# A change to a kernel

A Trainium2 kernel in Tile for eight cores. Each change is traced through the code before it is run; then its result is given, and at the end why.

## The inputs

From the reference program:

~~~python
kernel_name = 'mk_decoder_preln_d1_seqx_r4_a5c9f9'
~~~

The reference program's inputs, by name, type and shape, before any split over the cores:

~~~text
x: bfloat16 [16, 256, 256]
ctx_1024: bfloat16 [16, 256, 256]
L0_attn_w_qkv: bfloat16 [256, 768]
L0_attn_w_out: bfloat16 [256, 256]
L0_attn_b_out: bfloat16 [256]
L0_xattn_ln_media_w: bfloat16 [256]
L0_xattn_ln_media_b: bfloat16 [256]
L0_xattn_ln_lat_w: bfloat16 [256]
L0_xattn_ln_lat_b: bfloat16 [256]
L0_xattn_Wq: bfloat16 [256, 512]
L0_xattn_Wk: bfloat16 [256, 512]
L0_xattn_Wv: bfloat16 [256, 512]
L0_xattn_Wout: bfloat16 [512, 256]
L0_ffn_Wm: bfloat16 [256, 256]
L0_ffn_bm: bfloat16 [256]
L0_ffn_expert_emb: bfloat16 [32, 16]
L0_ffn_W1: bfloat16 [16, 32, 128]
L0_ffn_b1: bfloat16 [16, 128]
L0_ffn_W2: bfloat16 [16, 128, 32]
L0_ffn_b2: bfloat16 [16, 32]
L0_ffn_Wo: bfloat16 [256, 256]
L0_ffn_bo: bfloat16 [256]
~~~

## The kernel

This version passes the check below.

~~~python
import contextlib
import itertools
import numpy as np
from concourse import bass, mybir
from concourse.kernels.custom_comms.operand import DstId, remote_transfer
from concourse.libnrt import (
    TRN2_NUM_CORES_PER_NODE as NODE,
    PhysicalAddress,
    get_dma_mask_from_physical,
    logical_to_physical_core_id,
)
BF = mybir.dt.bfloat16
F32 = mybir.dt.float32
ALU = mybir.AluOpType
ACTF = mybir.ActivationFunctionType
AX = mybir.AxisListType
EPS = 1e-5
RMAX = 1.0e18
RMIN = 1.0e-18
def input_shard_spec():
    sh = (("core_a", "core_b", "hbm"), None, None)
    return {"x": sh, "ctx_1024": sh}
def _const_arrays():
    eye = np.ascontiguousarray((np.eye(128, dtype=np.float32).view(np.uint32) >> 16).astype(np.uint16))
    theta = (1.0 / 10000.0 ** (np.arange(0, 16, 2, dtype=np.float32) / np.float32(16))).astype(np.float32)
    ang = np.outer(np.concatenate([np.arange(j, 256, 2) for j in range(2)]).astype(np.float32), theta)
    d = np.arange(128) % 16
    cf = np.zeros((128, 82), np.float32)
    cf[:, 0:64] = eye.view(np.float32)
    cf[:, 64:80] = -1e-6 * np.arange(16)
    for y in range(2):
        cf[:, 80 + y] = np.arange(128) // 16 % 2 == y
    rt = np.zeros((128, 2, 256), np.float32)
    rt[:, 0] = np.cos(ang).T[d % 8]
    rt[:, 1] = np.sin(ang).T[d % 8] * np.where(d < 8, -1.0, 1.0)[:, None]
    return cf, rt
def kernel(tc, ins, outs):
    nc = tc.nc
    cf_a, rt_a = _const_arrays()
    cf_d = nc.inline_tensor(cf_a, name="cftab")
    rt_d = nc.inline_tensor(rt_a, name="rttab")
    with contextlib.ExitStack() as es:
        pool = lambda n, b, **k: es.enter_context(tc.tile_pool(name=n, bufs=b, **k))
        cp = pool("const", 1)
        wp = pool("work", 2)
        rp = pool("res", 2)
        big = pool("big", 2, space=bass.MemoryType.PSUM)
        mmp = pool("mm", 2, space=bass.MemoryType.PSUM)
        def ps(g, shape, dt=F32):
            t = mmp.tile([128, 512], F32, name=f"mm{g}", tag=f"mm{g}")
            ap = t[:]
            if dt == BF:
                ap = ap.bitcast(BF)
            n = int(np.prod(shape[1:]))
            ap = ap[:, 0:n]
            if len(shape) == 3:
                ap = ap.rearrange("p (a b) -> p a b", a=shape[1])
            elif len(shape) == 4:
                ap = ap.rearrange("p (a b c) -> p a b c", a=shape[1], b=shape[2])
            return ap
        def bg():
            return big.tile([128, 2, 512], F32, name="bgt", tag="bgt")
        def mm(out, l, r, start=True, stop=True):
            nc.tensor.matmul(out, l, r, start=start, stop=stop)
        def wload(name, src, shape, q=None):
            t = cp.tile(shape, BF, name=name)
            (q or nc.sync).dma_start(out=t[:], in_=src)
            return t
        cf = cp.tile([128, 82], F32, name="cf")
        rt = cp.tile([128, 2, 256], F32, name="rt")
        x_sb = [wload("x0", ins["x"][0].rearrange("(p j) d -> p j d", j=2), [128, 2, 256])]
        nc.scalar.dma_start(out=cf[:], in_=cf_d[:])
        wqkv = cp.tile([128, 2, 768], BF, name="wqkv")
        for a, e in ((0, 512), (512, 768)):
            nc.scalar.dma_start(out=wqkv[:, :, a:e], in_=ins["L0_attn_w_qkv"].rearrange("(c p) n -> p c n", p=128)[:, :, a:e])
        x_sb.append(wload("x1i", ins["x"][1].rearrange("(p j) d -> p j d", j=2), [128, 2, 256]))
        nc.sync.dma_start(out=rt[:], in_=rt_d[:])
        c_sb = [wload(f"c{b}", ins["ctx_1024"][b].rearrange("(p j) d -> p j d", j=2), [128, 2, 256]) for b in range(2)]
        ident = cf[:, 0:64].bitcast(BF)
        nhalf = cp.tile([128, 2], F32, name="nhalf")
        nc.gpsimd.memset(nhalf[:], -0.5)
        warm = cp.tile([128, 2], F32, name="warm")
        nc.scalar.activation(warm[:], nhalf[:], ACTF.Exp)
        zero = cp.tile([128, 512], BF, name="zero")
        nc.vector.memset(zero[:].bitcast(F32), 0.0)
        vec = cp.tile([128, 128], BF, name="vec")
        nc.gpsimd.memset(vec[:].bitcast(F32), 0.0)
        wout = wload("wout", ins["L0_attn_w_out"].rearrange("(c p) n -> p c n", p=128), [128, 2, 256], nc.scalar)
        bout = wload("bout", ins["L0_attn_b_out"][:].unsqueeze(0), [1, 256], nc.scalar)
        for i, n in enumerate(["L0_xattn_ln_media_w", "L0_xattn_ln_media_b", "L0_xattn_ln_lat_w", "L0_xattn_ln_lat_b", "L0_ffn_bm"]):
            nc.sync.dma_start(out=vec[2 * i:2 * i + 2, :], in_=ins[n].rearrange("(c p) -> c p", p=128))
        nc.sync.dma_start(out=vec[10:26, :], in_=ins["L0_ffn_b1"][:, :])
        wk = wload("wk", ins["L0_xattn_Wk"].rearrange("(c p) n -> p c n", p=128), [128, 2, 512])
        wv = wload("wv", ins["L0_xattn_Wv"].rearrange("(c p) n -> p c n", p=128), [128, 2, 512])
        wq = wload("wq", ins["L0_xattn_Wq"].rearrange("(c p) n -> p c n", p=128), [128, 2, 512])
        wo2 = wload("wo2", ins["L0_xattn_Wout"].rearrange("(c p) n -> p c n", p=128), [128, 4, 256])
        wm = wload("wm", ins["L0_ffn_Wm"].rearrange("(c p) n -> p c n", p=128), [128, 2, 256])
        w1 = cp.tile([128, 16, 128], BF, name="w1")
        w2 = cp.tile([128, 16, 32], BF, name="w2")
        embD = cp.tile([128, 64], BF, name="embD")
        b2bd = cp.tile([128, 256], BF, name="b2bd")
        def load_ffn():
            nc.gpsimd.memset(embD[:].bitcast(F32), 0.0)
            nc.gpsimd.memset(b2bd[:].bitcast(F32), 0.0)
            for a in range(4):
                nc.sync.dma_start(out=embD[32 * a:32 * a + 32, 16 * a:16 * a + 16], in_=ins["L0_ffn_expert_emb"][:, :])
            for a in range(4):
                nc.sync.dma_start(out=w1[32 * a:32 * a + 32], in_=ins["L0_ffn_W1"].rearrange("e d i -> d e i"))
            nc.sync.dma_start(out=w2[:], in_=ins["L0_ffn_W2"].rearrange("e i o -> i e o"))
            for h in range(8):
                nc.sync.dma_start(out=b2bd[16 * h:16 * h + 16, 32 * h:32 * h + 32], in_=ins["L0_ffn_b2"][:, :])
            for v in va_:
                nc.gpsimd.memset(v[:, :, :, 16:17], 1.0)
            for v in xv_:
                nc.gpsimd.memset(v[:, :, :, 64:65], 1.0)
            nc.gpsimd.memset(ones[:], 1.0)
            nc.gpsimd.memset(ones_r[:], 1.0)
        wo = cp.tile([128, 2, 256], BF, name="wo")
        bo = cp.tile([1, 256], BF, name="bo")
        va_ = [cp.tile([128, 2, 16, 17], BF, name=f"va{b}") for b in range(2)]
        xv_ = [cp.tile([128, 4, 8, 65], BF, name=f"xv{b}") for b in range(2)]
        RC = cp.tile([128, 2, 2, 24], F32, name="RC")
        ones = cp.tile([128, 1], BF, name="ones")
        ones_r = cp.tile([1, 128], BF, name="ones_r")
        vecT = cp.tile([128, 26], F32, name="vecT")
        b2T = cp.tile([128, 2, 128], BF, name="b2T")
        b2wo = cp.tile([128, 256], BF, name="b2wo")
        wr = cp.tile([128, 2, 512], BF, name="wr")
        for i in range(2):
            nc.scalar.copy(wr[:].rearrange("p c (h y d) -> p c h y d", y=2, d=8)[:, :, :, i, :], wqkv[:, :, 0:512].rearrange("p c (h y d) -> p c h y d", y=2, d=8)[:, :, :, 1 - i, :])
        def setup_x():
            pv = ps(0, [128, 128], BF)
            nc.tensor.transpose(pv, vec[:], ident)
            nc.vector.tensor_copy(vecT[:], pv[:, 0:26])
        def setup_ffn():
            nc.sync.dma_start(out=wo[:], in_=ins["L0_ffn_Wo"].rearrange("(c p) n -> p c n", p=128))
            nc.sync.dma_start(out=bo[:], in_=ins["L0_ffn_bo"][:].unsqueeze(0))
            pb = ps(1, [128, 2, 128], BF)
            for c in range(2):
                nc.tensor.transpose(pb[:, c], b2bd[:, 128 * c:128 * c + 128], ident)
            nc.vector.tensor_copy(b2T[:], pb)
            pw = ps(1, [128, 256])
            for c in range(2):
                mm(pw, b2T[:, c], wo[:, c, :], c == 0, c == 1)
            nc.vector.tensor_copy(b2wo[:], pw)
        def warm_up(n):
            t = ps(1, [128, 512])
            for _ in range(n):
                mm(t, zero[:, 0:128], zero[:])
        def stats(src, j, mv):
            st = wp.tile([128, 6], F32, name="st", tag="st", bufs=4)
            nc.vector.bn_stats(st[:], src)
            nc.vector.bn_aggr(mv[:, j, :], st[:])
        def ln_factor(mv, tag, double=False):
            ve = wp.tile([128, 2], F32, name="ve", tag="ve" + tag)
            nc.vector.tensor_scalar(ve[:], mv[:, :, 1], 1.0 + EPS if double else 1.0, EPS * EPS if double else EPS, op0=ALU.mult, op1=ALU.add)
            rs = wp.tile([128, 2], F32, name="rs", tag="rs" + tag)
            nc.gpsimd.tensor_tensor(rs[:], ve[:], nhalf[:, 0:2], op=ALU.pow)
            return mv, rs
        def ln_stats(src, tag):
            mv = wp.tile([128, 2, 2], F32, name="mv", tag="mv" + tag)
            for j in range(2):
                stats(src[:, j, :], j, mv)
            return ln_factor(mv, tag)
        def ln_apply(b, src, st):
            mv, rs = st
            xn = wp.tile([128, 2, 256], BF, name="xn", tag="xn")
            for j in range(2):
                nc.vector.tensor_scalar(xn[:, j, :], src[:, j, :], mv[:, j, 0:1], rs[:, j:j + 1], op0=ALU.subtract, op1=ALU.mult)
            pt = ps(b, [128, 2, 256], BF)
            for c in range(2):
                for j in range(2):
                    nc.tensor.transpose(pt[:, c, 128 * j:128 * j + 128], xn[:, j, 128 * c:128 * c + 128], ident)
            return pt
        def run(*gens):
            for g in gens:
                for _ in g:
                    pass
        S = [dict() for _ in range(2)]
        def attn_norm(b):
            pt = ln_apply(b, x_sb[b][:], S[b]["st"])
            xnT = wp.tile([128, 2, 256], BF, name="xnT", tag="xnT")
            nc.scalar.copy(xnT[:], pt)
            S[b].update(xnT=xnT, qk=cp.tile([128, 2, 2, 256], BF, name=f"qk{b}"), qT=cp.tile([128, 2, 2, 256], BF, name=f"qT{b}"))
        def attn_qk(b, c2):
            xnT = S[b]["xnT"]
            if (b, c2) == (0, 0):
                t = bg()
                parts = [(slice(0, 2), t[:])]
                outs_ = [t[:, i] for i in range(2)]
            else:
                parts = [(slice(i, i + 1), ps(b, [128, 1, 512])) for i in range(2)]
                outs_ = [p[1][:, 0] for p in parts]
            for i, t in enumerate(outs_):
                o = 256 * i + 128 * c2
                for c in range(2):
                    mm(t[:, 0:256], wqkv[:, c, o:o + 128], xnT[:, c, :], c == 0, c == 1)
                for c in range(2):
                    mm(t[:, 256:512], wr[:, c, o:o + 128], xnT[:, c, :], c == 0, c == 1)
            S[b]["qkp", c2] = parts
        def attn_rope(b, c2):
            qk, qT = S[b]["qk"], S[b]["qT"]
            t1 = wp.tile([128, 2, 256], BF, name="t1", tag="t1")
            t2 = wp.tile([128, 2, 256], BF, name="t2", tag="t2")
            for sl, t in S[b]["qkp", c2]:
                n = sl.stop - sl.start
                nc.vector.tensor_tensor(t1[:, sl], t[:, :, 0:256], rt[:, 0].unsqueeze(1).to_broadcast([128, n, 256]), op=ALU.mult)
                nc.vector.tensor_tensor(t2[:, sl], t[:, :, 256:512], rt[:, 1].unsqueeze(1).to_broadcast([128, n, 256]), op=ALU.mult)
            nc.vector.tensor_tensor(qk[:, c2], t1[:], t2[:], op=ALU.add)
            for y in range(2):
                nc.vector.tensor_scalar(qT[:, c2, y], qk[:, c2, 0], cf[:, 80 + y:81 + y], None, op0=ALU.mult)
        def attn_v(b):
            xnT = S[b]["xnT"]
            pvv = ps(b, [128, 2, 256])
            for j in range(2):
                for c in range(2):
                    mm(pvv[:, j], xnT[:, c, 128 * j:128 * j + 128], wqkv[:, c, 512:768], c == 0, c == 1)
            nc.vector.tensor_copy(va_[b][:, :, :, 0:16], pvv.rearrange("p j (h d) -> p j h d", d=16))
        def new_P():
            return wp.tile([128, 8192], BF, name="P", tag="P")
        def attn_scores(b):
            P = S[b]["P"] = new_P()
            qT, kT = S[b]["qT"], S[b]["qk"]
            for c in range(2):
                for r2 in range(2):
                    for kt in range(2):
                        t = bg()
                        for ri in range(2):
                            r = 2 * r2 + ri
                            mm(t[:, ri, :], kT[32 * r:32 * r + 32, c, 1, 128 * kt:128 * kt + 128], qT[32 * r:32 * r + 32, c].rearrange("p y t -> p (y t)"))
                        o = 4096 * kt + 2048 * c + 1024 * r2
                        nc.scalar.activation(P[:, o:o + 1024], t[:].rearrange("p r q -> p (r q)"), ACTF.Exp, scale=0.25)
                        yield
        def safe_block(b, s_ps, n, scale, dsts):
            nm = wp.tile([128, 1], F32, name="snm", tag="snm")
            nc.vector.tensor_reduce(nm[:], s_ps, axis=AX.X, op=ALU.max, negate=True)
            nc.vector.tensor_scalar(nm[:], nm[:], scale, None, op0=ALU.mult)
            e = wp.tile([128, 512], BF, name="sex", tag="sex", bufs=1)
            nc.scalar.activation(e[:, 0:n], s_ps, ACTF.Exp, bias=nm[:], scale=scale)
            pt = ps(b, [128, n], BF)
            for k in range(n // 128):
                nc.tensor.transpose(pt[:, 128 * k:128 * k + 128], e[:, 128 * k:128 * k + 128], ident)
            nc.vector.tensor_copy(dsts, pt.rearrange("p (k q) -> p k q", q=128))
        def attn_scores_safe(b):
            P = S[b]["P"] = new_P()
            qT, kT = S[b]["qT"], S[b]["qk"]
            Pv = P[:].rearrange("p (k h q) -> p k h q", k=2, h=16)
            for j in range(2):
                for h in range(16):
                    c, r, y = h // 8, (h // 2) % 4, h % 2
                    sp = ps(b, [128, 256])
                    mm(sp, qT[32 * r:32 * r + 32, c, y, 128 * j:128 * j + 128], kT[32 * r:32 * r + 32, c, 1, :])
                    safe_block(b, sp, 256, 0.25, Pv[:, :, h, 128 * j:128 * j + 128])
        def attn_out(b):
            s = S[b]
            va = va_[b]
            Pv = s["P"][:].rearrange("p (k h q) -> p k h q", k=2, h=16)
            x1 = s["x1"] = rp.tile([128, 2, 256], F32, name="x1", tag="x1")
            os_, oTs = [], []
            for j in range(2):
                po = ps(b, [128, 16, 17])
                for c in range(2):
                    for h in range(8 * c, 8 * c + 8):
                        for kt in range(2):
                            mm(po[:, h, :], Pv[:, kt, h, 128 * j:128 * j + 128], va[:, kt, h, :], kt == 0, kt == 1)
                    if c == 0:
                        yield
                rc = RC[:, b, j, 0:16]
                nc.vector.reciprocal(rc, po[:, :, 16])
                o = wp.tile([128, 16, 16], BF, name="o", tag="o", bufs=4)
                nc.vector.tensor_tensor(o[:], po[:, :, 0:16], rc.unsqueeze(2).to_broadcast([128, 16, 16]), op=ALU.mult)
                os_.append(o)
                yield
            for j in range(2):
                pt2 = ps(b, [128, 2, 128], BF)
                for c in range(2):
                    nc.tensor.transpose(pt2[:, c, :], os_[j][:].rearrange("p h d -> p (h d)")[:, 128 * c:128 * c + 128], ident)
                oT = wp.tile([128, 2, 128], BF, name="oT", tag="oT")
                nc.vector.tensor_copy(oT[:], pt2)
                oTs.append(oT)
                yield
            mv = s["zmv"] = wp.tile([128, 2, 2], F32, name="mv", tag="mvz")
            for j in range(2):
                py = ps(b, [128, 256])
                mm(py, ones_r[:], bout[:], True, False)
                for c in range(2):
                    mm(py, oTs[j][:, c, :], wout[:, c, :], False, c == 1)
                nc.vector.tensor_tensor(x1[:, j, :], py, x_sb[b][:, j, :], op=ALU.add)
                stats(x1[:, j, :], j, mv)
                yield
        def x_ctx(b):
            s = S[b]
            s["cst"] = ln_stats(c_sb[b][:], "c")
            kv = wp.tile([128, 2, 512], BF, name="kv", tag="kv")
            xk = wp.tile([128, 4, 512], BF, name="xk", tag="xk")
            s.update(kv=kv, xk=xk, xv=xv_[b])
            yield
            pt = ln_apply(b, c_sb[b][:], s["cst"])
            yield
            for c in range(2):
                nc.vector.tensor_scalar(kv[:, c, 0:256], pt[:, c, :], vecT[:, 0 + c:1 + c], vecT[:, 2 + c:3 + c], op0=ALU.mult, op1=ALU.add)
            yield
            for m2 in range(2):
                x_k(b, 0, m2)
                yield
            yield from x_v(b, 0)
        def x_k(b, half, m2):
            kv, xk = S[b]["kv"], S[b]["xk"]
            pk = ps(b, [128, 2, 256])
            for mi in range(2):
                m = 2 * m2 + mi
                for c in range(2):
                    mm(pk[:, mi, :], wk[:, c, 128 * m:128 * m + 128], kv[:, c, 256 * half:256 * half + 256], c == 0, c == 1)
            nc.vector.tensor_copy(xk[:, 2 * m2:2 * m2 + 2, 256 * half:256 * half + 256], pk)
        def x_v(b, half):
            kv, xv = S[b]["kv"], S[b]["xv"]
            for k2 in range(2):
                kt = 2 * half + k2
                pvv = ps(b, [128, 512])
                for c in range(2):
                    mm(pvv, kv[:, c, 128 * kt:128 * kt + 128], wv[:, c, :], c == 0, c == 1)
                nc.vector.tensor_copy(xv[:, kt, :, 0:64], pvv.rearrange("p (h d) -> p h d", d=64))
                yield
        def x_norm(b):
            s = S[b]
            st = ln_factor(s["zmv"], "z", True)
            yield
            pt = ln_apply(b, s["x1"][:], st)
            yield
            for c in range(2):
                nc.vector.tensor_scalar(s["kv"][:, c, 256:512], pt[:, c, :], vecT[:, 4 + c:5 + c], vecT[:, 6 + c:7 + c], op0=ALU.mult, op1=ALU.add)
            s["xq"] = wp.tile([128, 4, 256], BF, name="xq", tag="xq")
            yield
        def x_q(b, m2):
            kv, xq = S[b]["kv"], S[b]["xq"]
            pk = ps(b, [128, 2, 256])
            for mi in range(2):
                m = 2 * m2 + mi
                for c in range(2):
                    mm(pk[:, mi, :], wq[:, c, 128 * m:128 * m + 128], kv[:, c, 256:512], c == 0, c == 1)
            (nc.vector.tensor_copy if m2 else nc.scalar.copy)(xq[:, 2 * m2:2 * m2 + 2, :], pk)
        def x_scores(b, k2, m2):
            s = S[b]
            xk, xq = s["xk"], s["xq"]
            Pv = s["P"][:].rearrange("p (h k q) -> p h k q", h=8, k=4)
            for c in (2 * m2, 2 * m2 + 1):
                t = bg()
                for ki in range(2):
                    kt = 2 * k2 + ki
                    for r in range(2):
                        mm(t[:, r, 256 * ki:256 * ki + 256], xk[64 * r:64 * r + 64, c, 128 * kt:128 * kt + 128], xq[64 * r:64 * r + 64, c, :])
                nc.scalar.activation(Pv[:, 2 * c:2 * c + 2, 2 * k2:2 * k2 + 2, :].rearrange("p r k q -> p r (k q)"), t[:], ACTF.Exp, scale=0.125)
                yield
        def x_scores_safe(b):
            s = S[b]
            xk, xq = s["xk"], s["xq"]
            Pv = s["P"][:].rearrange("p (h k q) -> p h k q", h=8, k=4)
            for j in range(2):
                for h in range(8):
                    rows = slice(64 * (h % 2), 64 * (h % 2) + 64)
                    sp = ps(b, [128, 512])
                    mm(sp, xq[rows, h // 2, 128 * j:128 * j + 128], xk[rows, h // 2, :])
                    safe_block(b, sp, 512, 0.125, Pv[:, h, :, 128 * j:128 * j + 128])
        def x_out(b):
            s = S[b]
            xv, x1 = s["xv"], s["x1"]
            Pv = s["P"][:].rearrange("p (h k q) -> p h k q", h=8, k=4)
            x2 = s["x2"]
            o2 = [wp.tile([128, 8, 64], BF, name="xo", tag="xo", bufs=4) for _ in range(2)]
            for hh in range(2):
                for j in range(2):
                    po = ps(b, [128, 4, 65])
                    for h4 in range(4):
                        h = 4 * hh + h4
                        for kt in range(4):
                            mm(po[:, h4, :], Pv[:, h, kt, 128 * j:128 * j + 128], xv[:, kt, h, :], kt == 0, kt == 3)
                        if h4 == 1:
                            yield
                    rc = RC[:, b, j, 16 + 4 * hh:20 + 4 * hh]
                    nc.vector.reciprocal(rc, po[:, :, 64])
                    nc.vector.tensor_tensor(o2[j][:, 4 * hh:4 * hh + 4, :], po[:, :, 0:64], rc.unsqueeze(2).to_broadcast([128, 4, 64]), op=ALU.mult)
                    yield
            oTs = []
            for j in range(2):
                pt2 = ps(b, [128, 4, 128], BF)
                for c in range(4):
                    nc.tensor.transpose(pt2[:, c, :], o2[j][:].rearrange("p h d -> p (h d)")[:, 128 * c:128 * c + 128], ident)
                oT = wp.tile([128, 4, 128], BF, name="xoT", tag="xoT")
                nc.vector.tensor_copy(oT[:], pt2)
                oTs.append(oT)
                yield
            mv = s["fmv"] = wp.tile([128, 2, 2], F32, name="mv", tag="mvf")
            for j in range(2):
                py = ps(b, [128, 256])
                for c in range(4):
                    mm(py, oTs[j][:, c, :], wo2[:, c, :], c == 0, c == 3)
                nc.vector.tensor_tensor(x2[:, j, :], py, x1[:, j, :], op=ALU.add)
                stats(x2[:, j, :], j, mv)
                yield
        def bad_flag():
            rcf = RC[:].rearrange("p b j h -> p (b j h)")
            fx = wp.tile([128, 2], F32, name="fmx", tag="fmx")
            nc.vector.tensor_reduce(fx[:, 0:1], rcf, axis=AX.X, op=ALU.max)
            nc.vector.tensor_reduce(fx[:, 1:2], rcf, axis=AX.X, op=ALU.min)
            g1 = wp.tile([128, 1], F32, name="fg1", tag="fg1")
            nc.vector.tensor_scalar(g1[:], fx[:, 0:1], RMAX, None, op0=ALU.is_le)
            nc.vector.scalar_tensor_tensor(good[:], fx[:, 1:2].to_broadcast([128, 32]), RMIN, g1[:].to_broadcast([128, 32]), op0=ALU.is_ge, op1=ALU.mult)
            with tc.collective(replica_groups=[list(range(8))], shared_outs=[goods[:]], sems=1) as cc:
                inc = cc.remote_dma_broadcast_einops(goods[:], good[:], remote_sem=cc.sems[0], repeat="R p f -> S p R f")
                cc.wait_inc(cc.sems[0], inc, acquire=[goods[:]])
            pf = ps(1, [128, 256])
            mm(pf[0:1, :], ones[:], goods[:].rearrange("p r f -> p (r f)"))
            ft = wp.tile([1, 1], F32, name="fft", tag="fft")
            nc.vector.tensor_reduce(ft[:], pf[0:1, :], axis=AX.X, op=ALU.add)
            fl = wp.tile([1, 1], mybir.dt.int32, name="ffl", tag="ffl")
            nc.vector.tensor_scalar(fl[:], ft[:], 128.0 * 256 - 0.5, None, op0=ALU.is_lt)
            return fl
        def rexp(x, tmp):
            nc.scalar.activation(x, x, ACTF.Tanh, scale=0.5)
            nc.vector.tensor_scalar(tmp, x, -1.0, 1.0, op0=ALU.mult, op1=ALU.add)
            nc.vector.reciprocal(tmp, tmp)
            nc.vector.scalar_tensor_tensor(x, x, 1.0, tmp, op0=ALU.add, op1=ALU.mult)
        def ffn_pre(b):
            s = S[b]
            st = ln_factor(s["fmv"], "f")
            yield
            pt = ln_apply(b, s["x2"][:], st)
            fT = wp.tile([128, 2, 256], BF, name="fT", tag="fT")
            nc.vector.tensor_copy(fT[:], pt)
            yield
            ph = ps(b, [128, 2, 256])
            for c2 in range(2):
                for c in range(2):
                    mm(ph[:, c2], wm[:, c, 128 * c2:128 * c2 + 128], fT[:, c, :], c == 0, c == 1)
            for c2 in range(2):
                nc.vector.tensor_scalar(s["hT"][:, c2, :], ph[:, c2], vecT[:, 8 + c2:9 + c2], None, op0=ALU.add)
            yield
        def ffn_route(b):
            s = S[b]
            hT, wd = s["hT"], s["wd"]
            pl = ps(b, [128, 16, 16])
            for j in range(2):
                for c in range(2):
                    mm(pl[:, 8 * j + 4 * c:8 * j + 4 * c + 4, :].rearrange("p h e -> p (h e)"), hT[:, c, 128 * j:128 * j + 128], embD[:])
            B3 = [128, 16, 16]
            f32 = lambda n, shape: wp.tile(shape, F32, name=n, tag=n)
            L, Lm, E, Et = (f32(n, B3) for n in ("L", "Lm", "E", "Et"))
            mx, sm, rs = f32("mx", [128, 2, 16]), f32("sm", [128, 16]), f32("rsm", [128, 16])
            wide = lambda a: a.unsqueeze(2).to_broadcast(B3)
            nc.vector.tensor_tensor(L[:], pl, cf[:, 64:80].unsqueeze(1).to_broadcast(B3), op=ALU.add)
            nc.vector.tensor_reduce(mx[:, 0], L[:], axis=AX.X, op=ALU.max)
            nc.gpsimd.tensor_tensor(E[:], L[:], wide(mx[:, 0]), op=ALU.subtract)
            nc.vector.tensor_tensor(Lm[:], L[:], wide(mx[:, 0]), op=ALU.is_equal)
            nc.vector.scalar_tensor_tensor(Lm[:], Lm[:], -3.0e38, L[:], op0=ALU.mult, op1=ALU.add)
            nc.vector.tensor_reduce(mx[:, 1], Lm[:], axis=AX.X, op=ALU.max)
            nc.vector.tensor_tensor(Lm[:], L[:], wide(mx[:, 1]), op=ALU.is_ge)
            rexp(E[:], Et[:])
            nc.vector.tensor_reduce(sm[:], E[:], axis=AX.X, op=ALU.add)
            nc.vector.reciprocal(rs[:], sm[:])
            nc.vector.tensor_tensor(Lm[:], Lm[:], E[:], op=ALU.mult)
            nc.vector.tensor_tensor(wd[:].rearrange("p g h e -> p (g h) e"), Lm[:], wide(rs[:]), op=ALU.mult)
            pu = ps(b, [128, 2, 128], BF)
            for j in range(2):
                nc.tensor.transpose(pu[:, j], wd[:, 2 * j:2 * j + 2].rearrange("p g h e -> p (g h e)"), ident)
            nc.vector.tensor_copy(s["wdT"][:], pu)
        def ffn(b):
            s = S[b]
            hT, wd, cmb = s["hT"], s["wd"], s["cmb"]
            for q in range(2):
                acc = wp.tile([128, 2, 4, 32], F32, name="acc", tag="acc")
                for g in range(4):
                    y = [ps(b, [128, 4, 4, 32]) for _ in range(2)]
                    for ei in range(4):
                        e = 4 * g + ei
                        t = bg()
                        for r in range(2):
                            hp = 2 * q + r
                            mm(t[:, r, :], w1[32 * hp:32 * hp + 32, e, :], hT[32 * hp:32 * hp + 32].rearrange("p c t -> p (c t)"))
                        hm = wp.tile([128, 2, 2, 256], BF, name="hm", tag="hm", bufs=6)
                        nc.scalar.activation(hm[:].rearrange("p r c t -> p r (c t)"), t[:], ACTF.Gelu, bias=vecT[:, 10 + e:11 + e])
                        for r in range(2):
                            for j in range(2):
                                for c in range(2):
                                    mm(y[r][:, 2 * j + c, ei, :], hm[:, r, c, 128 * j:128 * j + 128], w2[:, e, :])
                    Ym = wp.tile([128, 2, 4, 4, 32], BF, name="Ym", tag="Ym")
                    for r in range(2):
                        nc.vector.tensor_tensor(Ym[:, r], y[r], wd[:, :, 2 * q + r, 4 * g:4 * g + 4].unsqueeze(3).to_broadcast([128, 4, 4, 32]), op=ALU.mult)
                    y1 = wp.tile([128, 2, 4, 2, 32], BF, name="y1", tag="y1")
                    Yv, yv = Ym[:].rearrange("p r g e o -> p (r g) e o"), y1[:].rearrange("p r g e o -> p (r g) e o")
                    nc.vector.tensor_tensor(yv, Yv[:, :, 0:2], Yv[:, :, 2:4], op=ALU.add)
                    av = acc[:].rearrange("p r g o -> p (r g) o")
                    if g == 0:
                        nc.vector.tensor_tensor(av, yv[:, :, 0], yv[:, :, 1], op=ALU.add)
                        continue
                    y2 = wp.tile([128, 2, 4, 32], F32, name="y2", tag="y2")
                    nc.vector.tensor_tensor(y2[:].rearrange("p r g o -> p (r g) o"), yv[:, :, 0], yv[:, :, 1], op=ALU.add)
                    if g < 3:
                        nc.vector.tensor_tensor(acc[:], acc[:], y2[:], op=ALU.add)
                    else:
                        nc.vector.tensor_tensor(cmb[:, :, 2 * q:2 * q + 2, :].rearrange("p g r o -> p r g o"), acc[:], y2[:], op=ALU.add)
        def ffn_tail(b):
            s = S[b]
            cmb, wdT, x2, ot = s["cmb"], s["wdT"], s["x2"], s["ot"]
            cTs = []
            for j in range(2):
                pc = ps(b, [128, 2, 128], BF)
                for c in range(2):
                    nc.tensor.transpose(pc[:, c, :], cmb[:, 2 * j + c].rearrange("p h o -> p (h o)"), ident)
                cT = wp.tile([128, 2, 128], BF, name="cT", tag="cT", bufs=4)
                nc.vector.tensor_copy(cT[:], pc)
                cTs.append(cT)
            for j in range(2):
                pf = ps(b, [128, 256])
                mm(pf, ones_r[:], bo[:], True, False)
                mm(pf, wdT[:, j], b2wo[:], False, False)
                for c in range(2):
                    mm(pf, cTs[j][:, c, :], wo[:, c, :], False, c == 1)
                nc.vector.tensor_tensor(ot[:, j, :], pf, x2[:, j, :], op=ALU.add)
        every = cp.tile([128, 2, 7, 2, 256], BF, name="every")
        again = nc.dram_tensor("again", [2, 7, 128, 512], BF, kind="Internal")
        good = cp.tile([128, 32], BF, name="good")
        goods = cp.tile([128, 8, 32], BF, name="goods")
        outv = outs[0].rearrange("(r b) (p j) d -> b j p r d", b=2, j=2)
        def arms():
            for arm in tc.SwitchCoreId([mybir.EngineType.Pool, mybir.EngineType.SP], n=2 * NODE):
                phys = [logical_to_physical_core_id(arm.logical % NODE - arm.logical % 8 + r, arm.node_id_4 & 1, trn_type="TRN2") for r in range(8)]
                rank = arm.logical % 8
                assert phys[rank] == arm.pa.phys
                yield rank, phys, [get_dma_mask_from_physical(p, phys[0]) for p in phys]
        def to_root(cc, rank, phys, masks, sem, src, dst):
            pa = PhysicalAddress.from_phys(phys[0])
            cc.remote_dma_fused([remote_transfer(
                dst_ids=[DstId(rid=pa.rid, pnc=pa.pnc)], dma_engine_mask=masks[rank], remote_sem=sem.sem, src=src, dst=dst)])
        def gather(cc, b):
            ot = S[b]["ot"]
            for j in range(2):
                (nc.scalar if b else nc.sync).dma_start(out=outv[b, j, :, 0, :], in_=ot[:, j])
            for rank, phys, masks in arms():
                if rank:
                    for j in range(2):
                        to_root(cc, rank, phys, masks, cc.sems[2 * b + j], ot[:, j], every[:, b, rank - 1, j])
                else:
                    if b == 0:
                        cc.wait_entry_barrier(synchronizes=[every[:], again[:]])
                    n = sum(bin(m).count("1") for m in masks[1:])
                    for j in range(2):
                        cc.wait_inc(cc.sems[2 * b + j], n, acquire=[every[:, b, :, j]])
                        nc.sync.dma_start(out=outv[b, j, :, 1:8, :], in_=every[:, b, :, j])
        def gather_again(cc):
            for b in range(2):
                for j in range(2):
                    nc.sync.dma_start(out=outv[b, j, :, 0, :], in_=S[b]["ot"][:, j])
            for rank, phys, masks in arms():
                if rank:
                    for b in range(2):
                        to_root(cc, rank, phys, masks, cc.sems[4], S[b]["ot"][:].rearrange("p j d -> p (j d)"), again[b, rank - 1])
                else:
                    cc.wait_inc(cc.sems[4], 2 * sum(bin(m).count("1") for m in masks[1:]), acquire=[again[:]])
                    for b in range(2):
                        nc.sync.dma_start(out=outs[0].rearrange("(r b) (p j) d -> b r p (j d)", b=2, j=2)[b, 1:8], in_=again[b])
        for b in range(2):
            S[b].update(
                ot=cp.tile([128, 2, 256], BF, name=f"ot{b}"),
                x2=cp.tile([128, 2, 256], F32, name=f"x2_{b}"),
                hT=cp.tile([128, 2, 256], BF, name=f"hT{b}"),
                wd=cp.tile([128, 4, 4, 16], BF, name=f"wd{b}"),
                wdT=cp.tile([128, 2, 128], BF, name=f"wdT{b}"),
                cmb=cp.tile([128, 4, 4, 32], BF, name=f"cmb{b}"),
            )
        load_ffn()
        A, X, C, O, Z, V, U, F = ({} for _ in range(8))
        for b in range(2):
            A[b], C[b], O[b], Z[b], U[b], F[b] = attn_scores(b), x_ctx(b), attn_out(b), x_norm(b), x_out(b), ffn_pre(b)
            X[b] = itertools.chain(*(x_scores(b, k2, m2) for m2 in range(2) for k2 in range(2)))
            V[b] = x_v(b, 1)
        def go(*steps):
            for g in steps:
                next(g, None)
        with tc.manual_schedule():
            warm_up(10)
            for b in range(2):
                S[b]["st"] = ln_stats(x_sb[b][:], "a")
            attn_norm(0)
            attn_qk(0, 0)
            attn_norm(1)
            go(C[0], C[1])
            attn_qk(0, 1)
            attn_rope(0, 0)
            attn_qk(1, 0)
            go(A[0], A[0])
            attn_rope(0, 1)
            go(A[0], A[0])
            setup_x()
            go(C[0])
            attn_rope(1, 0)
            go(A[0])
            attn_v(0)
            go(A[0])
            attn_qk(1, 1)
            go(C[0], A[0], C[0], A[0], C[0])
            attn_rope(1, 1)
            go(A[1], C[0], A[1], O[0], A[1], O[0], O[0], A[1], O[0])
            go(C[0], A[1], O[0], O[0], A[1], O[0], O[0])
            attn_v(1)
            go(A[1], Z[0], A[1], C[1], Z[0], C[1])
            go(O[1], Z[0], O[1])
            S[0]["P"] = new_P()
            x_q(0, 0)
            x_k(0, 1, 0)
            go(X[0], X[0], O[1])
            x_q(0, 1)
            go(X[0], O[1], X[0])
            x_k(0, 1, 1)
            go(O[1], X[0], O[1], V[0], X[0], O[1], O[1], V[0], X[0], Z[1])
            go(C[1], X[0], C[1], Z[1], C[1], Z[1], U[0], U[0])
            S[1]["P"] = new_P()
            x_q(1, 0)
            x_k(1, 1, 0)
            go(X[1], C[1], U[0], X[1], U[0])
            x_q(1, 1)
            go(X[1], U[0], X[1], U[0])
            x_k(1, 1, 1)
            go(X[1], U[0], U[0], X[1], V[1], U[0], U[0], X[1], V[1], U[0], U[0], X[1], F[0], F[0], F[0])
        for g in (A, X, C, O, Z, V):
            run(*g.values())
        run(U[0], F[0])
        ffn_route(0)
        ffn(0)
        run(U[1], F[1])
        setup_ffn()
        ffn_route(1)
        fl = bad_flag()
        with tc.collective(replica_groups=[list(range(8))], shared_outs=[every[:], again[:]], sems=5) as cc:
            for b in range(2):
                if b:
                    ffn(b)
                ffn_tail(b)
                gather(cc, b)
            bad = nc.values_load(fl[:], min_val=0, max_val=1, skip_runtime_bounds_check_because="the flag is a comparison's result")
            with tc.If(bad != 0, preferred_fallthrough_block=False):
                for b in range(2):
                    attn_scores_safe(b)
                    run(attn_out(b), x_norm(b))
                    S[b]["P"] = new_P()
                    for m2 in range(2):
                        x_q(b, m2)
                        x_k(b, 1, m2)
                    x_scores_safe(b)
                    run(x_v(b, 1), x_out(b), ffn_pre(b))
                    ffn_route(b)
                    ffn(b)
                    ffn_tail(b)
                gather_again(cc)
~~~

## The check

Each version is built for the chip and then run in the instruction-level simulator with its race detector on. The run must end, and the outputs must be finite and agree with the reference within bounds. A version can fail by a data race, a semaphore race, a deadlock, NaN or inf, wrong values, a read of memory that it has not written, or a refusal by the build. The simulator fills memory that was never written with NaN and refuses most reads of bytes that still belong to an earlier tile. Tile gives a tile its slot at its first write; tiles of one tag take their slots in the order in which the code first writes them, while other ready work may be reordered; a deadlock over slots is found when the kernel is built. The race detector takes semaphore waits and drains, with what follows from them, as order. Queue order serves between TensorE's matmuls and transposes, except in the row-tile case below; on another engine it does not order a compute instruction's write after an earlier compute instruction's read, whatever the distance. It also counts as data races, when nothing orders them, two engines on one PSUM bank and 32-partition quadrant, reads included; two matmuls from different row tiles of one tiling mode into one bank and quadrant; and two Pool instructions in which different Q7 cores both read or both write the same 16 partitions, the cores being counted from each operand's start partition. A wait on an engine's compute instruction covers its earlier compute instructions. Most reads of SBUF or PSUM bytes last written under another tensor's name are refused, padding included.

## Change 1, to the kernel above

~~~diff
--- before.py
+++ after.py
@@ -95,7 +95,7 @@
         wq = wload("wq", ins["L0_xattn_Wq"].rearrange("(c p) n -> p c n", p=128), [128, 2, 512])
         wo2 = wload("wo2", ins["L0_xattn_Wout"].rearrange("(c p) n -> p c n", p=128), [128, 4, 256])
         wm = wload("wm", ins["L0_ffn_Wm"].rearrange("(c p) n -> p c n", p=128), [128, 2, 256])
-        w1 = cp.tile([128, 16, 128], BF, name="w1")
+        w1 = cp.tile([128, 4, 16, 128], BF, name="w1")
         w2 = cp.tile([128, 16, 32], BF, name="w2")
         embD = cp.tile([128, 64], BF, name="embD")
         b2bd = cp.tile([128, 256], BF, name="b2bd")
@@ -105,10 +105,12 @@
             for a in range(4):
                 nc.sync.dma_start(out=embD[32 * a:32 * a + 32, 16 * a:16 * a + 16], in_=ins["L0_ffn_expert_emb"][:, :])
             for a in range(4):
-                nc.sync.dma_start(out=w1[32 * a:32 * a + 32], in_=ins["L0_ffn_W1"].rearrange("e d i -> d e i"))
+                nc.sync.dma_start(out=w1[32 * a:32 * a + 32, a], in_=ins["L0_ffn_W1"].rearrange("e d i -> d e i"))
             nc.sync.dma_start(out=w2[:], in_=ins["L0_ffn_W2"].rearrange("e i o -> i e o"))
             for h in range(8):
                 nc.sync.dma_start(out=b2bd[16 * h:16 * h + 16, 32 * h:32 * h + 32], in_=ins["L0_ffn_b2"][:, :])
+            for a in range(4):
+                nc.gpsimd.memset(w1[:, a].rearrange("p e i -> p (e i)").bitcast(F32), 0.0)
             for v in va_:
                 nc.gpsimd.memset(v[:, :, :, 16:17], 1.0)
             for v in xv_:
@@ -197,7 +199,8 @@
                     mm(t[:, 0:256], wqkv[:, c, o:o + 128], xnT[:, c, :], c == 0, c == 1)
                 for c in range(2):
                     mm(t[:, 256:512], wr[:, c, o:o + 128], xnT[:, c, :], c == 0, c == 1)
-            S[b]["qkp", c2] = parts
+                S[b]["qkp", c2] = parts
+                yield
         def attn_rope(b, c2):
             qk, qT = S[b]["qk"], S[b]["qT"]
             t1 = wp.tile([128, 2, 256], BF, name="t1", tag="t1")
@@ -225,6 +228,7 @@
                 for r2 in range(2):
                     for kt in range(2):
                         t = bg()
+                        mm(t[:, 0, :], zero[:, 0:128], zero[:])
                         for ri in range(2):
                             r = 2 * r2 + ri
                             mm(t[:, ri, :], kT[32 * r:32 * r + 32, c, 1, 128 * kt:128 * kt + 128], qT[32 * r:32 * r + 32, c].rearrange("p y t -> p (y t)"))
@@ -288,38 +292,38 @@
                 nc.vector.tensor_tensor(x1[:, j, :], py, x_sb[b][:, j, :], op=ALU.add)
                 stats(x1[:, j, :], j, mv)
                 yield
-        def x_ctx(b):
+        def x_ctx(b, g):
             s = S[b]
             s["cst"] = ln_stats(c_sb[b][:], "c")
             kv = wp.tile([128, 2, 512], BF, name="kv", tag="kv")
             xk = wp.tile([128, 4, 512], BF, name="xk", tag="xk")
             s.update(kv=kv, xk=xk, xv=xv_[b])
             yield
-            pt = ln_apply(b, c_sb[b][:], s["cst"])
+            pt = ln_apply(g, c_sb[b][:], s["cst"])
             yield
             for c in range(2):
                 nc.vector.tensor_scalar(kv[:, c, 0:256], pt[:, c, :], vecT[:, 0 + c:1 + c], vecT[:, 2 + c:3 + c], op0=ALU.mult, op1=ALU.add)
             yield
             for m2 in range(2):
-                x_k(b, 0, m2)
-                yield
-            yield from x_v(b, 0)
-        def x_k(b, half, m2):
+                x_k(b, 0, m2, 1)
+                yield
+            yield from x_v(b, 0, 1)
+        def x_k(b, half, m2, g=None, act=False):
             kv, xk = S[b]["kv"], S[b]["xk"]
-            pk = ps(b, [128, 2, 256])
+            pk = ps(b if g is None else g, [128, 2, 256])
             for mi in range(2):
                 m = 2 * m2 + mi
                 for c in range(2):
                     mm(pk[:, mi, :], wk[:, c, 128 * m:128 * m + 128], kv[:, c, 256 * half:256 * half + 256], c == 0, c == 1)
-            nc.vector.tensor_copy(xk[:, 2 * m2:2 * m2 + 2, 256 * half:256 * half + 256], pk)
-        def x_v(b, half):
+            (nc.scalar.copy if act else nc.vector.tensor_copy)(xk[:, 2 * m2:2 * m2 + 2, 256 * half:256 * half + 256], pk)
+        def x_v(b, half, g=None, act=False):
             kv, xv = S[b]["kv"], S[b]["xv"]
             for k2 in range(2):
                 kt = 2 * half + k2
-                pvv = ps(b, [128, 512])
+                pvv = ps(b if g is None else g, [128, 512])
                 for c in range(2):
                     mm(pvv, kv[:, c, 128 * kt:128 * kt + 128], wv[:, c, :], c == 0, c == 1)
-                nc.vector.tensor_copy(xv[:, kt, :, 0:64], pvv.rearrange("p (h d) -> p h d", d=64))
+                (nc.scalar.copy if act else nc.vector.tensor_copy)(xv[:, kt, :, 0:64], pvv.rearrange("p (h d) -> p h d", d=64))
                 yield
         def x_norm(b):
             s = S[b]
@@ -475,7 +479,7 @@
                         t = bg()
                         for r in range(2):
                             hp = 2 * q + r
-                            mm(t[:, r, :], w1[32 * hp:32 * hp + 32, e, :], hT[32 * hp:32 * hp + 32].rearrange("p c t -> p (c t)"))
+                            mm(t[:, r, :], w1[:, hp, e, :], hT[:].rearrange("p c t -> p (c t)"))
                         hm = wp.tile([128, 2, 2, 256], BF, name="hm", tag="hm", bufs=6)
                         nc.scalar.activation(hm[:].rearrange("p r c t -> p r (c t)"), t[:], ACTF.Gelu, bias=vecT[:, 10 + e:11 + e])
                         for r in range(2):
@@ -567,12 +571,13 @@
                 wdT=cp.tile([128, 2, 128], BF, name=f"wdT{b}"),
                 cmb=cp.tile([128, 4, 4, 32], BF, name=f"cmb{b}"),
             )
-        load_ffn()
-        A, X, C, O, Z, V, U, F = ({} for _ in range(8))
+        A, X, C, O, Z, V, U, F, Q = ({} for _ in range(9))
         for b in range(2):
-            A[b], C[b], O[b], Z[b], U[b], F[b] = attn_scores(b), x_ctx(b), attn_out(b), x_norm(b), x_out(b), ffn_pre(b)
-            X[b] = itertools.chain(*(x_scores(b, k2, m2) for m2 in range(2) for k2 in range(2)))
+            A[b], C[b], O[b], Z[b], U[b], F[b] = attn_scores(b), x_ctx(b, b), attn_out(b), x_norm(b), x_out(b), ffn_pre(b)
+            X[b] = itertools.chain(*(x_scores(b, k2, m2) for m2 in range(2) for k2 in (1, 0)))
             V[b] = x_v(b, 1)
+            for c in range(2):
+                Q[b, c] = attn_qk(b, c)
         def go(*steps):
             for g in steps:
                 next(g, None)
@@ -581,46 +586,43 @@
             for b in range(2):
                 S[b]["st"] = ln_stats(x_sb[b][:], "a")
             attn_norm(0)
-            attn_qk(0, 0)
+            go(Q[0, 0], Q[0, 0])
             attn_norm(1)
-            go(C[0], C[1])
-            attn_qk(0, 1)
+            go(Q[0, 1], Q[0, 1])
             attn_rope(0, 0)
-            attn_qk(1, 0)
+            go(Q[1, 0], Q[1, 0])
             go(A[0], A[0])
             attn_rope(0, 1)
+            go(C[0], A[0], A[0])
+            attn_rope(1, 0)
+            attn_v(0)
             go(A[0], A[0])
+            go(Q[1, 1], A[0], Q[1, 1], C[0], A[0])
             setup_x()
-            go(C[0])
-            attn_rope(1, 0)
-            go(A[0])
-            attn_v(0)
-            go(A[0])
-            attn_qk(1, 1)
-            go(C[0], A[0], C[0], A[0], C[0])
+            go(A[1], C[0])
             attn_rope(1, 1)
-            go(A[1], C[0], A[1], O[0], A[1], O[0], O[0], A[1], O[0])
-            go(C[0], A[1], O[0], O[0], A[1], O[0], O[0])
+            go(A[1], O[0], O[0], A[1], O[0], O[0], A[1])
+            go(C[0], O[0], O[0], A[1], O[0], C[0], O[0])
             attn_v(1)
-            go(A[1], Z[0], A[1], C[1], Z[0], C[1])
-            go(O[1], Z[0], O[1])
+            go(A[1], A[1], Z[0], A[1], C[0], Z[0], C[0], Z[0])
+            go(O[1], O[1])
             S[0]["P"] = new_P()
             x_q(0, 0)
-            x_k(0, 1, 0)
-            go(X[0], X[0], O[1])
+            x_k(0, 1, 0, act=True)
+            go(O[1], X[0], X[0], O[1], X[0], O[1], X[0], O[1])
             x_q(0, 1)
-            go(X[0], O[1], X[0])
             x_k(0, 1, 1)
-            go(O[1], X[0], O[1], V[0], X[0], O[1], O[1], V[0], X[0], Z[1])
-            go(C[1], X[0], C[1], Z[1], C[1], Z[1], U[0], U[0])
+            go(X[0], O[1], X[0], O[1], X[0], C[1], X[0], Z[1])
+            go(V[0], C[1], Z[1], V[0], C[1], Z[1])
+            go(U[0])
             S[1]["P"] = new_P()
             x_q(1, 0)
             x_k(1, 1, 0)
-            go(X[1], C[1], U[0], X[1], U[0])
+            go(X[1], X[1], C[1], U[0], C[1], U[0], X[1], U[0], X[1])
             x_q(1, 1)
-            go(X[1], U[0], X[1], U[0])
             x_k(1, 1, 1)
-            go(X[1], U[0], U[0], X[1], V[1], U[0], U[0], X[1], V[1], U[0], U[0], X[1], F[0], F[0], F[0])
+            go(X[1], U[0], X[1], U[0], U[0], X[1], C[1], X[1], C[1], U[0], V[1], U[0], U[0], V[1], U[0], U[0], F[0], F[0], F[0])
+        load_ffn()
         for g in (A, X, C, O, Z, V):
             run(*g.values())
         run(U[0], F[0])
~~~

### Trace

1. The hunks in order.
   - `w1` grows from [128,16,128] to [128,4,16,128] bf16.
   - `load_ffn`: each W1 DMA goes to `w1[32a:32a+32, a]`; a new Pool memset zeroes `w1[:, a]` after the DMAs.
   - `attn_qk` becomes a generator with one yield per i.
   - `attn_scores`: a zero matmul into `t[:, 0, :]` of the bgt tile.
   - `x_ctx`, `x_k`, `x_v`: a PSUM group argument g and a flag that moves the copy to ScalarE.
   - `ffn`: the matmul takes 128 rows, `w1[:, hp, e, :]` against `hT[:]`.
   - `load_ffn()` is removed from before the generator setup; Q is added; `x_scores` order becomes k2 in (1, 0).
   - The manual schedule is rewritten; `load_ffn()` stands after it.

2. Space. `w1` goes from 16·128·2 = 4096 to 16384 bytes per partition, +12 KiB. The large residents include two P buffers (32 KiB), `every` (14336 bytes) and weights near 30 KiB; with all the other tiles the pools come to about 195 KiB, below the 208 KiB the Trainium skill gives as usable. Space closes.

3. `attn_qk` as a generator. Is each one driven to its end before its rope? `go(Q[0, 0], Q[0, 0])` runs i = 0 and i = 1; `S[b]["qkp", c2] = parts` is set on the first trip, with all PSUM views already in `parts`. Q[0,1] and Q[1,0] get two steps; Q[1,1] gets two in `go(Q[1, 1], A[0], Q[1, 1], C[0], A[0])`, before `attn_rope(1, 1)`. Each body starts lazily, after its `attn_norm`. This closes.

4. The zero matmul. It writes 512 columns of bank 0 of t with start=True; the r = 2·r2 matmul then writes the same 512 columns with start=True and overwrites. Full-height and 32-row matmuls are different tiling modes, and the check's conflict rule names row tiles of one mode. Values unaffected.

5. Step counts. A[0]: 2, 4, 6, 8, with the fifth after `attn_rope(0, 1)`. A[1]: 1, 4, 5, 8, with c = 1 after `attn_rope(1, 1)`. C[0] takes its third step, which reads `vecT`, after `setup_x()`. O[0] gets 4 + 4 = 8 steps before Z[0] begins. X[0] starts with k2 = 1, m2 = 0, which needs `x_k(0, 1, 0)`: issued just before. X[1]'s third step, k2 = 0, follows C[1]'s fourth, which fills that half of `xk`. The reordered reads are served.

6. The ffn matmul. [128,128] by [128,512] fills one bank. A correct result needs block hp of `w1` to hold W1 on rows 32hp..32hp+31 and zeros elsewhere. What does `load_ffn` leave? Trip a = 0: the DMA writes `w1[0:32, 0]`. Later `nc.gpsimd.memset(w1[:, a].rearrange("p e i -> p (e i)").bitcast(F32), 0.0)` covers all 128 partitions of block 0, including those rows. The code writes the DMA first, so the tracked write-after-write edge places the memset after it. For a = 3 the same occurs on rows 96..127. All of `w1` ends as zero, so the hidden layer would be gelu of b1 alone: finite and wrong.

7. The move of `load_ffn()`. What else does it write? Besides the FFN weights it holds `nc.gpsimd.memset(v[:, :, :, 16:17], 1.0)` for `va_`, `v[:, :, :, 64:65]` for `xv_`, and the memsets of `ones` and `ones_r`. Are these read inside the manual schedule, now issued before it?
   - `attn_out(0)` first runs in `go(A[1], O[0], O[0], A[1], O[0], O[0], A[1])`. Its matmul is `mm(po[:, h, :], Pv[...], va[:, kt, h, :], ...)`, 17 columns wide. `attn_v(0)` wrote only `va_[b][:, :, :, 0:16]`, so column 16 has no writer yet.
   - `nc.vector.reciprocal(rc, po[:, :, 16])` then takes the sum from that column.
   - The seventh O[0] step does `mm(py, ones_r[:], bout[:], True, False)`; nothing at all has written `ones_r`.
   - `x_out(0)` reads `xv[:, kt, h, :]` with 65 columns while `x_v` filled 0:64.

8. Could the memset still come first at run time? Dependencies follow the order in which the code writes the accesses. A read written before a write makes a write-after-read edge, which holds the memset behind the matmul. No other line writes column 16, column 64 or `ones_r`: `wp`/`cp` tiles are not cleared on allocation. So on every schedule the first attention output reads bytes that were never written, and in `ones_r`'s case a tile with no first write to give it a slot.

9. Remaining places. `embD`, `b2bd`, `w2` and `w1` are read only in `ffn_route`, `ffn` and `setup_ffn`, all after the moved call. `act=True` writes SBUF from PSUM on ScalarE, legal for that engine. `x_ctx` with g: C[1] uses group 1 throughout, and C[0] moves its x_k and x_v tiles to group 1, each copied out within the same step, so none of these moved tiles is held across a step.

10. Weighing. Two faults are certain: the unwritten ones column and `ones_r` (step 7), and the zeroed `w1` (step 6). The first is met at `attn_out(0)`, long before any FFN matmul, and also before its NaN could reach an output. The forecast is a refused read of unwritten memory; wrong values would come only behind it.

Verdict before the run: it reads memory that it has not written, or goes out of bounds (chance of passing: 2 in 100).

### Result

The version read memory that it had not written, or went out of bounds.

~~~text
concourse.bass_interp.WorkerFailure: Worker process crashed during simulation: 1 (exit code 1), 2 (exit code 1), 3 (exit code 1), 4 (exit code 1), 5 (exit code 1), 6 (exit code 1), 7 (exit code 1), 8 (exit code 1)
Worker 1 raised RuntimeError: Attempt to read data for sbuf tensor va0_158 (id: 30) accessed memory that's partially uninitialized
(The other workers' errors are in this exception's `raised`, and on stderr.)
~~~

## Trying a fix

Step 7 found it. The message's tensor `va0_158` is `va_[0]`, read by the first `attn_out(0)` with column 16 unwritten; all eight workers fail alike. Column 64 of `xv_` and `ones_r` are the same slip, and step 6's zeroed `w1` waits behind them.

~~~diff
--- before.py
+++ after.py
@@ -106,10 +106,10 @@
                 nc.sync.dma_start(out=embD[32 * a:32 * a + 32, 16 * a:16 * a + 16], in_=ins["L0_ffn_expert_emb"][:, :])
             for a in range(4):
+                nc.gpsimd.memset(w1[:, a].rearrange("p e i -> p (e i)").bitcast(F32), 0.0)
                 nc.sync.dma_start(out=w1[32 * a:32 * a + 32, a], in_=ins["L0_ffn_W1"].rearrange("e d i -> d e i"))
             nc.sync.dma_start(out=w2[:], in_=ins["L0_ffn_W2"].rearrange("e i o -> i e o"))
             for h in range(8):
                 nc.sync.dma_start(out=b2bd[16 * h:16 * h + 16, 32 * h:32 * h + 32], in_=ins["L0_ffn_b2"][:, :])
-            for a in range(4):
-                nc.gpsimd.memset(w1[:, a].rearrange("p e i -> p (e i)").bitcast(F32), 0.0)
+        def fill_ones():
             for v in va_:
                 nc.gpsimd.memset(v[:, :, :, 16:17], 1.0)
@@ -582,4 +582,5 @@
             for g in steps:
                 next(g, None)
+        fill_ones()
         with tc.manual_schedule():
             warm_up(10)
~~~

`fill_ones()` now writes both ones columns, `ones` and `ones_r` before the schedule, while the FFN loads stay late. Each `w1` block is zeroed before its DMA, so rows 32a to 32a+31 keep the weights. No space is added. Recounted steps give O 8, X 8 and U[0] 12, each after its inputs. The remaining risk is the zero matmul at full height followed by a 32-row tile in one bank, which rests on their different tiling modes. Chance of passing: 82 in 100.

The patched version passed the check.

The run confirms the patch whole; no run tested the `w1` hunk alone, and the patched version was not run on a chip. It cures both faults. It gives up the memset's place after the DMAs: each W1 DMA now waits for its block's fill. "all eight workers fail alike" goes too far: all eight exited with code 1, but the printed read error is worker 1's.

## Why change 1 failed

Dependencies follow the order in which the code writes the accesses, so a constant fill has to be written before the first read of its bytes. Before the change, the early `load_ffn()` call protected the ones columns and `ones_r`. A chip would be harmed too: multiplied by `P`, the column makes the softmax denominator, and stale bytes there give wrong sums (not run). In the same way, a fill under a partial load has to be written before the load.

The trace in hindsight. The forecast was right. Step 7 decided it, and step 8 showed that no schedule lets the memset come first. Step 8 is loose where it calls `ones_r` "a tile with no first write": its first write is the memset in the moved `load_ffn()`, which is written after the read. Step 1 gives `x_ctx` a ScalarE flag, but only `x_k` and `x_v` take `act`. Step 2's "weights near 30 KiB" is rough: with the grown `w1` the weight tiles come to about 36 KiB, and space still closes. The first run did not reach `ones_r`, `xv_` or the zeroed `w1` of step 6; the patched version mends them together with the column.

To carry over. When a helper that mixes loads with constant fills is moved past its old call site, check every tile it writes for a reader now written earlier, including single columns that a wider operand takes in.
